# A change to a kernel

A Trainium2 kernel in raw Bass. Each change is traced through the code before it is run; then its result is given, and at the end why.

## The inputs

The reference program's inputs, by name, type and shape:

~~~text
x: float32 [4096, 256]
adj: int32 [4096, 4096]
L0_gnn_W_self: float32 [256, 256]
L0_gnn_b_self: float32 [256]
L0_gnn_W_nb: float32 [256, 256]
L0_gnn_b_nb: float32 [256]
L0_gnn_W_comb: float32 [512, 256]
L0_gnn_b_comb: float32 [256]
L0_ffn_Wg: float32 [256, 8]
L0_ffn_bg: float32 [8]
L0_ffn_W1: float32 [8, 256, 256]
L0_ffn_b1: float32 [8, 256]
L0_ffn_W2: float32 [8, 256, 256]
L0_ffn_b2: float32 [8, 256]
~~~

## The kernel

This version passes the check below. Parts that the changes do not touch are left out, as marked.

~~~python
from contextlib import ExitStack
import concourse.bass as bass
from concourse import mybir
ALU = mybir.AluOpType
ACT = mybir.ActivationFunctionType
AX = mybir.AxisListType
F32 = mybir.dt.float32
F16 = mybir.dt.float16
F8 = mybir.dt.float8e4
I32 = mybir.dt.int32
U32 = mybir.dt.uint32
RED = bass.bass_isa.ReduceOp
P = 128
Q = 32
G = P // Q
EPS = 1e-5
XS = 2.0 ** 11
def gnn_moe_kernel(nc, x, adj, W_self, b_self, W_nb, b_nb, W_comb, b_comb, Wg, bg, W1, b1, W2, b2, out):
    N, D = x.shape
    E, _, H = W1.shape
    NT = N // P
    B = 4
    NG = NT // B
    KT = D // P
    NQ = N // G
    TT = 2 * P
    CAP = N + TT
    ET = -(-((2 * N + E * (TT - 1)) // TT) // B) * B
    DUM = ET - 2 * N // TT
    RW = 2 * D + 2
    assert D == H == 2 * P and N % (G * P) == 0 and E == 8 and B == 4
    xs_dram = nc.dram_tensor("dispatched", (E * CAP + DUM * TT, RW), F16, kind="Internal").ap()
    yp_dram = nc.dram_tensor("pair_out", (2 * N + (E + DUM) * TT, D), F32, kind="Internal").ap()
    x_v = x.rearrange("(g k c e) d -> g k c (e d)", g=G, k=NG, c=Q, e=B)
    out_v = out.rearrange("(g k c e) d -> g k c (e d)", g=G, k=NG, c=Q, e=B)
    adj_v = adj.rearrange("(b k r e) (g j) -> k e g r b j", b=G, k=NG, r=Q, e=B, g=G)
    yp_v = yp_dram[0:2 * N, :].rearrange("(g k c e) d -> g k c (e d)", g=G, k=NG, c=Q, e=2 * B)
    with ExitStack() as ctx:
        def sb(name, shape, dt):
            return ctx.enter_context(nc.sbuf_tensor(name, shape, dt))
        def sem(name):
            return ctx.enter_context(nc.semaphore(name))
        bank = [ctx.enter_context(nc.psum_tensor(f"bank{i}", [P, 512], F32)) for i in range(8)]
        acc = bank[0:2]
        zbank = bank[0:2] + bank[4:6]
        tps = bank[2:4]
        fold = bank[4:6]
        wps = bank[6:8]
        cbank = bank[7]
        lbank, rbank, tbank = bank[4:6], bank[7], bank[6]
        x_sb = sb("x_sb", [P, NT, D], F32)
        rows = sb("rows", [P, NT * RW], F16)
        row16 = rows[:, :].rearrange("p (t d) -> p t d", t=NT)
        self_sb = rows[:, :].bitcast(F32).rearrange("p (t d) -> p t d", t=NT)
        z_flat = sb("z_flat", [P, NT * (D + 1)], F16)
        z_hi = z_flat[:, :].rearrange("p (t d) -> p t d", t=NT)
        z_lo = sb("z_lo", [P, NT, D], F16)
        stage = sb("stage", [P, 4, 2, NQ], I32)
        mask = sb("mask", [P, 2, G, NQ], F8)
        maskT = sb("maskT", [P, 4, G * NQ], F8)
# ... lines 61 to 94 left out
        both = sb("both", [P, B, E], F16)
# ... lines 96 to 119 left out
        shs = sb("shs", [P, E], F32)
        sc2 = sb("sc2", [P, E], F32)
        cntt = sb("cntt", [P, E], F32)
        nti = sb("nti", [P, E], F32)
        cinc = sb("cinc", [P, E], F32)
        coef = sb("coef", [P, E], F32)
        onesE = sb("onesE", [P, E], F32)
        texp = sb("texp", [P, ET], F32)
        tjmp = sb("tjmp", [P, ET], F32)
        padf = sb("padf", [P, E], F32)
        tab = sb("tab", [P, 2, ET], I32)
        padrow = sb("padrow", [P, E], I32)
        pad = sb("pad", [P, 2, 2 * D], F16)
        padn = sb("padn", [P, E + DUM, 2], I32)
        mask16 = mask[:, :, :, :].rearrange("p a b c -> p (a b c)").bitcast(F16)
        wf = mask16[:, 0:4 * KT * D].rearrange("p (q t n) -> p q t n", q=2, t=KT)
        hl = mask16[:, 4 * KT * D:4 * KT * D + 8 * D].rearrange("p (a n) -> p a n", a=4)
        b2_bc = z_flat[:, :].bitcast(F32)[:, 0:E * H].rearrange("p (e n) -> p e n", e=E)
        ring = stage[:, :, :, :].rearrange("p a b c -> p (a b c)").bitcast(F32)
        cuts = [0]
        def cut(n):
            cuts[0] += n
            assert cuts[0] <= 8 * NQ
            return ring[:, cuts[0] - n:cuts[0]]
        wraw = cut(4 * KT * D).rearrange("p (w t n) -> p w t n", w=4, t=KT)
# ... lines 145 to 148 left out
        R = 4
        erow = cut(R * RW).bitcast(F16).rearrange("p (a s n) -> p a s n", a=R, s=2)
        ehid = cut(2 * TT * KT).rearrange("p (a t n) -> p a t n", a=2, t=KT)
        ehl = cut(2 * TT * KT).bitcast(F16).rearrange("p (a q t n) -> p a q t n", a=2, q=2, t=KT)
        exT = cut(2 * TT * KT).bitcast(F16).rearrange("p (a q n) -> p a (q n)", a=2, q=4)
# ... lines 154 to 158 left out
        ysb = self_sb[:, 0:2 * R, 0:D].rearrange("p (a s) n -> p a s n", s=2)
# ... lines 160 to 177 left out
        s_dg, s_ts, s_x1, s_s2, s_ve2, s_rs2, s_rx2 = (sem(n) for n in (
            "degree_chain", "acc_read", "x1_made", "stats2_chain", "variance2", "rstd2", "scale2"))
        s_xh2, s_hi2, s_lo2, s_tp2, s_xT2, s_lgp = (sem(n) for n in (
            "normalised2", "hi2", "lo2", "transposed2", "transposed2_copied", "logits_product"))
        s_lg = sem("logits")
        s_rc, s_both, s_sl, s_rkp, s_slot = (sem(n) for n in ("route_chain", "one_hots", "slot_chain", "ranks", "slots"))
        s_id, s_sc = sem("pair_numbers"), [sem("first_dispatched"), sem("second_dispatched")]
        s_ew, s_emx, s_emr, s_ech, s_es, s_et, s_eh, s_el = (sem(n) for n in (
            "expert_weights_loaded", "expert_max", "expert_max_all", "expert_chain", "expert_scales", "expert_scaled",
            "expert_hi", "expert_lo"))
        s_tot, s_tch, s_tab, s_padw, s_dum = (sem(n) for n in (
            "totals", "table_chain", "tables", "pads_written", "dummies_written"))
        s_wd, s_wx, s_wc, s_wm = sem("logit_gap"), sem("gap_exp"), sem("mix_chain"), sem("mix_weights")
        s_er = [sem(f"expert_rows_loaded{i}") for i in range(R)]
        s_etp, s_exT, s_ehp, s_eg, s_ehi, s_elo, s_eyp, s_ey = (sem(n) for n in (
            "e_transposed", "e_transposed_copied", "e_hidden_product", "e_hidden", "e_hidden_hi", "e_hidden_lo",
            "e_out_product", "e_out"))
        s_ysc = [sem(f"outputs_scattered{i}") for i in range(R)]
        s_yl, s_o1, s_o2, s_out = [sem("pairs_loaded0"), sem("pairs_loaded1")], sem("first_added"), sem("second_added"), sem("out_written")
        class Chain:
            def __init__(self, eng, s, base):
                self.eng, self.s, self.base, self.n = eng, s, base, 0
            def __call__(self, ins):
                self.n += 1
                ins.then_inc(self.s, 1)
                self.eng.wait_ge(self.s, self.base + self.n)
        def flat(a, t):
            return a[:, at(t), :].rearrange("p o n -> p (o n)")
        def spread(a, n=B):
            return a[:, :].rearrange("p (o e) -> p o e", o=1).to_broadcast((P, n, E))
        def at(t, n=1):
            return slice(t, t + n) if isinstance(t, int) else bass.ds(t, n)
        def div(t, u, known, lag, n):
            return (known - lag) // n if known is not None else (B // n) * kreg[0] + (u - lag) // n
        kreg = [None]
        X1, NORM, LOGIT, SCORE, HOT, SLOT = 3, 4, 6, 9, 12, 15
        EMAX, ESCALE, ESPLIT = 4, 5, 6
        GATE_STEPS = NT + SLOT - B + 1
        def steps(eng, step, peel, end, total=None, tail=0):
            total = NT if total is None else total
            for t in range(B * peel):
                step(t, t, t)
            with eng.Fori(peel, total // B - tail) as k:
                kreg[0] = k
                for e in range(B):
                    step(B * k + e, e, None)
            for t in range(total - B * tail, end):
                step(t, t, t)
        def live(known, lag, total=None):
            total = NT if total is None else total
            return known is None or 0 <= known - lag < total
        def write_pads(eng, to, n, s):
            to = to.rearrange("(p s) n -> p s n", s=2)
            eng.dma_start(to[:, :, 0:2 * D], pad[:, :, :]).then_inc(s, 16)
            eng.dma_start(to[:, :, 2 * D:RW].bitcast(I32).rearrange("p s o -> p (s o)"), padn[:, n, :],
                          allow_slow_non_contiguous=True).then_inc(s, 16)
        def apart(eng):
            eng.nop(nofuse=True)
        block = ctx.enter_context(nc.Block())
        @block.sync
        def _(sp):
            def load_x(k, s):
                for g in range(G):
                    sp.dma_start(x_sb[Q * g:Q * g + Q, B * k:B * k + B, :].rearrange("p e d -> p (e d)"),
                                 x_v[g, k]).then_inc(s, 16)
            load_x(0, s_x[0])
            for w, m in enumerate((W_self, W_nb)):
                sp.dma_start(wraw[:, w], m.rearrange("(t p) n -> p t n", p=P)).then_inc(s_w, 16)
            sp.dma_start(wraw[:, 2:4].rearrange("p w t n -> p (w t) n"),
                         W_comb.rearrange("(t p) n -> p t n", p=P)).then_inc(s_w, 16)
            for k in range(1, NG):
                load_x(k, s_x[min(k, 3)])
            def load_adj(t, u, known):
                for h in range(2):
                    s = 2 * (u % 2) + h
                    if known is None or known >= 2:
                        sp.wait_ge((s_mD, s_mA)[h], t - 1)
                    for g in range(G):
                        if known is not None:
                            src = adj_v[t // B, t % B, g]
                        else:
                            src = adj_v[bass.ds(kreg[0], 1), u, g].rearrange("o r b j -> (o r) b j")
                        sp.dma_start(stage[Q * g:Q * g + Q, s], src[:, 2 * h:2 * h + 2, :]).then_inc(s_adj[s], 16)
            sp.wait_ge(s_cp, 1)
            sp.wait_ge(s_wf, 2)
            steps(sp, load_adj, 1, NT)
            sp.wait_ge(s_pad, 2)
            sp.wait_ge(s_tab, 2)
            for e in range(E):
                row = sp.value_load(padrow[0:1, e:e + 1], min_val=0, max_val=E * CAP - TT)
                write_pads(sp, xs_dram[bass.ds(row, TT), :], e, s_padw)
            sp.wait_ge(s_padw, 32 * E)
            sp.wait_ge(s_dum, 32 * DUM)
            for c in range(2):
                sp.wait_ge(s_sc[c], 16 * NT)
            def load_rows(t, u, known):
                a = u % R
                if known is None or known >= R:
                    sp.wait_ge(s_ysc[a], 32 * div(t, u, known, 0, R))
                row = sp.value_load(tab[0:1, 0, at(t)], min_val=0, max_val=E * CAP + (DUM - 1) * TT)
                sp.dma_start(erow[:, a], xs_dram[bass.ds(row, TT), :].rearrange("(p s) n -> p s n", s=2)).then_inc(s_er[a], 16)
            steps(sp, load_rows, 1, ET, ET)
            for a in range(R):
                sp.wait_ge(s_ysc[a], 32 * (ET // R))
            def load_pairs(k, par, first):
                if not first:
                    sp.wait_ge(s_o2, B * (k - 1))
                    apart(sp)
                for g in range(G):
                    src = yp_v[g, k] if first else yp_v[g, at(k)].rearrange("o c n -> (o c) n")
                    sp.dma_start(yin[Q * g:Q * g + Q, par].rearrange("p e k n -> p (e k n)"), src).then_inc(s_yl[par], 16)
            for k in range(2):
                load_pairs(k, k, True)
            with sp.Fori(1, NG // 2) as kk:
                for par in range(2):
                    load_pairs(2 * kk + par, par, False)
            sp.wait_ge(s_out, 16 * G * NG)
        @block.gpsimd
        def _(pool):
            gp = nc.gpsimd
            pool.dma_start(bcol[:, 0, :], b_self.rearrange("(t p) -> p t", p=P), allow_slow_non_contiguous=True).then_inc(s_small, 16)
            pool.dma_start(bcol[:, 1, :], b_nb.rearrange("(t p) -> p t", p=P), allow_slow_non_contiguous=True).then_inc(s_small, 16)
            pool.dma_start(bc_bc[:, :], b_comb.rearrange("(o n) -> o n", o=1).to_broadcast((P, D))).then_inc(s_small, 16)
            pool.dma_start(bg_bc[:, :], bg.rearrange("(o n) -> o n", o=1).to_broadcast((P, E))).then_inc(s_small, 16)
            pool.dma_start(wg_f[:, :, :], Wg.rearrange("(t p) n -> p t n", p=P)).then_inc(s_small, 16)
            gp.iota(diff[:, :], [[1, P]], base=0, channel_multiplier=-1).then_inc(s_io, 1)
            gp.memset(mhalf[:, :], -0.5).then_inc(s_io, 1)
            small = dict(channel_multiplier=0, allow_small_or_imprecise_dtypes=True)
            gp.iota(iota8[:, :], [[1, E]], base=0, **small).then_inc(s_io, 1)
            gp.iota(region[:, :], [[CAP, E]], base=0, **small).then_inc(s_io, 1)
            for g in range(G):
                pool.wait_ge(s_io, 4 + g)
                gp.iota(pid[Q * g:Q * g + Q, :, :], [[2 * P, NG], [2, B], [1, 2]], base=2 * NQ * g,
                        channel_multiplier=2 * B).then_inc(s_io, 1)
            pool.wait_ge(s_io, 8)
            gp.memset(pad[:, :, :], 0.0).then_inc(s_pad, 1)
            gp.iota(padn[:, :, :], [[TT, E + DUM], [1, 2]], base=2 * N, channel_multiplier=2).then_inc(s_pad, 1)
            def rstd(k):
                pool.wait_ge(s_ve, k + 1)
                gp.tensor_tensor(rs[:, 0, B * k:B * k + B], ve[:, 0, B * k:B * k + B], mhalf[:, :], ALU.pow).then_inc(s_rs, 1)
            rstd(0)
            pool.wait_ge(s_fmx, 2)
            gp.partition_all_reduce(fmr[:, :], fmx[:, :], P, RED.absmax).then_inc(s_fmr, 1)
            for k in range(1, NG):
                rstd(k)
            for e in range(E):
                pool.dma_start(b1c[:, e, :], b1[e].rearrange("(t p) -> p t", p=P), allow_slow_non_contiguous=True).then_inc(s_b12, 16)
            pool.wait_ge(s_pad, 2)
            for q in range(DUM):
                write_pads(pool, xs_dram[E * CAP + q * TT:E * CAP + (q + 1) * TT, :], E + q, s_dum)
            def expert_load(k):
                if k:
                    pool.wait_ge(s_el, 2 * k)
                for w, m in enumerate((W1, W2)):
                    pool.dma_start(wst[:, w], m[k].rearrange("(t p) n -> p t n", p=P)).then_inc(s_ew, 16)
            def expert_max(k):
                pool.wait_ge(s_emx, k + 1)
                gp.partition_all_reduce(emr[:, :], emx[:, :], P, RED.absmax).then_inc(s_emr, 1)
            def expert_scale(k):
                pool.wait_ge(s_es, k + 1)
                for w in range(2):
                    gp.tensor_scalar(wst[:, w], wst[:, w], s12[:, w:w + 1], None, ALU.mult).then_inc(s_et, 1)
            def expert_split(k):
                pool.wait_ge(s_et, 2 * k + 2)
                for w in range(2):
                    gp.tensor_copy(w12[:, k, w, 0], wst[:, w]).then_inc(s_eh, 1)
                pool.wait_ge(s_eh, 2 * k + 2)
                for w in range(2):
                    gp.tensor_tensor(w12[:, k, w, 1], wst[:, w], w12[:, k, w, 0], ALU.subtract).then_inc(s_el, 1)
            def numbers(k, c):
                gp.tensor_copy(self_sb[:, B * k:B * k + B, D:D + 1].bitcast(I32), pid[:, B * k:B * k + B, c:c + 1]).then_inc(s_id, 1)
            def dispatch(k, c):
                if c == 0:
                    pool.wait_ge(s_lo2, B * k + B)
                    pool.wait_ge(s_hi2, B * k + B)
                    pool.wait_ge(s_slot, k + 1)
                else:
                    pool.wait_ge(s_sc[0], 16 * B * (k + 1))
                numbers(k, c)
                pool.wait_ge(s_id, 2 * k + c + 1)
                for t in range(B * k, B * k + B):
                    gp.indirect_dma_start(
                        out=xs_dram[:, :], out_offset=bass.IndirectOffsetOnAxis(ap=slot[:, t, c:c + 1], axis=0),
                        in_=self_sb[:, t, :].bitcast(F16), in_offset=None).then_inc(s_sc[c], 16)
            expert_load(0)
            for s in range(GATE_STEPS + 1):
                if 0 <= s - X1 < NT:
                    t = s - X1
                    pool.wait_ge(s_ve2, t + 1)
                    gp.tensor_tensor(rs[:, 1, t:t + 1], ve[:, 1, t:t + 1], mhalf[:, 0:1], ALU.pow).then_inc(s_rs2, 1)
                for lag, part in ((EMAX, expert_max), (ESCALE, expert_scale), (ESPLIT, expert_split)):
                    if 0 <= s - lag < NT and (s - lag) % B == 0:
                        part((s - lag) // B)
                        if part is expert_split and s - lag + B < NT:
                            expert_load((s - lag) // B + 1)
                if s == NT + X1:
                    pool.wait_ge(s_mm, NT)
                    gp.iota(q256[:, :, :], [[0, E], [TT, N // TT]], base=0, **small).then_inc(s_iot, 1)
                    gp.iota(tio[:, :, :], [[1, ET], [0, E]], base=0, **small).then_inc(s_iot, 1)
                    pool.dma_start(b2_bc[:, :, :].rearrange("p e n -> p (e n)"),
                                   b2.rearrange("(o e) n -> o (e n)", o=1).to_broadcast((P, E * H))).then_inc(s_b2, 16)
                if s >= SLOT and s % B == SLOT % B:
                    dispatch((s - SLOT) // B, 0)
                if s > SLOT and s % B == (SLOT + 1) % B:
                    dispatch((s - SLOT) // B, 1)
            def scatter(t, u, known):
                pool.wait_ge(s_ey, t + 1)
                apart(pool)
                for s in range(2):
                    gp.indirect_dma_start(
                        out=yp_dram[:, :], out_offset=bass.IndirectOffsetOnAxis(
                            ap=erow[:, u % R, s, 2 * D:RW].bitcast(I32), axis=0),
                        in_=ysb[:, u % R, s, :], in_offset=None).then_inc(s_ysc[u % R], 16)
            steps(pool, scatter, 0, ET, ET)
        @block.scalar
        def _(act):
            sc = nc.scalar
            def setup_step(t, u, known):
                if live(known, 0):
                    if known is None or known >= 2:
                        act.wait_ge(s_lo, t - 1)
                    act.wait_ge(s_nb, div(t, u, known, 0, B) + 1)
                    sc.activation(xh[:, u % 2, :], flat(x_sb, t), ACT.Identity, bias=nbx[:, at(t)],
                                  scale=rs[:, 0, at(t)]).then_inc(s_xh, 1)
                    if known is None or known >= 4:
                        act.wait_ge(s_tp, t - 3)
                    act.wait_ge(s_xh, t + 1)
                    sc.copy(hl[:, u % 4, 0:D], xh[:, u % 2, :]).then_inc(s_hi, 1)
                if live(known, 2):
                    act.wait_ge(s_tp, t - 1)
                    if known is None or known >= 6:
                        act.wait_ge(s_zp, t - 5)
                    sc.copy(xT[:, (u - 2) % 4, :], tp16[(u - 2) % 2]).then_inc(s_xT, 1)
                if live(known, 4):
                    act.wait_ge(s_zp, t - 3)
                    sc.mul(z_hi[:, at(t - 4), 0:D].rearrange("p o d -> p (o d)"), zbank[(u - 4) % 4][:, D:2 * D],
                           2.0 ** -19).then_inc(s_zhi, 1)
            steps(act, setup_step, 2, NT + 4)
            def main_step(t, u, known):
                if live(known, 0):
                    s = 2 * (u % 2) + 1
                    act.wait_ge(s_adj[s], 64 * (div(t, u, known, 0, 2) + 1))
                    if known is None or known >= 2:
                        act.wait_ge(s_T, t - 1)
                    apart(act)
                    sc.activation(mask[:, u % 2, 2:4, :], stage[:, s], ACT.Sigmoid, bias=m100[:, 0:1], scale=200.0,
                                  saturate=False).then_inc(s_mA, 1)
                if live(known, NORM):
                    act.wait_ge(s_xh2, t - NORM + 1)
                    sc.copy(row16[:, at(t - NORM), 0:D].rearrange("p o d -> p (o d)"), xh[:, (u - NORM) % 2, :]).then_inc(s_hi2, 1)
                if live(known, LOGIT):
                    act.wait_ge(s_tp2, t - LOGIT + 1)
                    if known is None or known - LOGIT >= 4:
                        act.wait_ge(s_lgp, t - LOGIT - 3)
                    sc.copy(xT[:, (u - LOGIT) % 4, :], tps[(u - LOGIT) % 2][:, :]).then_inc(s_xT2, 1)
            act.wait_ge(s_cst, 1)
            act.wait_ge(s_zp, NT)
            steps(act, main_step, 3, NT + LOGIT)
            act.wait_ge(s_wd, 1)
            sc.activation(wexp[:, :], wdif[:, :], ACT.Exp).then_inc(s_wx, 1)
            def expert_step(t, u, known):
                ex = act.value_load(tab[0:1, 1, at(t)], min_val=0, max_val=E - 1)
                act.wait_ge(s_ehp, t + 1)
                if known is None or known >= 2:
                    act.wait_ge(s_elo, t - 1)
                for h in range(KT):
                    sc.activation(ehid[:, u % 2, h, :], acc[u % 2][:, TT * h:TT * h + TT], ACT.Gelu,
                                  bias=b1c[:, bass.ds(ex, 1), h], scale=sc1[:, bass.ds(ex, 1)]).then_inc(s_eg, 1)
                act.wait_ge(s_eg, 2 * t + 2)
                if known is None or known >= 2:
                    act.wait_ge(s_eyp, t - 1)
                sc.activation(ehl[:, u % 2, 0].rearrange("p t n -> p (t n)"), ehid[:, u % 2].rearrange("p t n -> p (t n)"),
                              ACT.Copy, scale=shs[:, bass.ds(ex, 1)]).then_inc(s_ehi, 1)
            act.wait_ge(s_tab, 2)
            act.wait_ge(s_b12, 16 * E)
            steps(act, expert_step, 1, ET, ET)
            with act.Fori(0, NG) as k:
                act.wait_ge(s_o2, B * k + B)
                for g in range(G):
                    act.dma_start(out_v[g, bass.ds(k, 1)].rearrange("o c n -> (o c) n"),
                                  x_sb[Q * g:Q * g + Q, bass.ds(B * k, B), :].rearrange("p e d -> p (e d)")).then_inc(s_out, 16)
        @block.vector
        def _(dve):
            v = nc.vector
            def stats_a(k):
                for e in range(B):
                    v.bn_stats(st6[:, 0, e, :], flat(x_sb, B * k + e)).then_inc(s_st, 1)
                dve.wait_ge(s_st, 2 * B * k + B)
                for e in range(B):
                    if e == 0:
                        apart(dve)
                    v.bn_aggr(mv[:, e, :], st6[:, 0, e, :]).then_inc(s_st, 1)
                dve.wait_ge(s_st, 2 * B * (k + 1))
                v.tensor_scalar(ve[:, 0, at(B * k, B)], mv[:, :, 1],
                                EPS, XS ** -2, ALU.add, ALU.mult).then_inc(s_ve, 1)
            def stats_b(k):
                dve.wait_ge(s_rs, k + 1)
                v.scalar_tensor_tensor(nbx[:, at(B * k, B)], mv[:, :, 0],
                                       -1.0, rs[:, 0, at(B * k, B)], ALU.mult, ALU.mult).then_inc(s_nb, 1)
            def powers(ch, out_, inv, mx):
                ch(v.tensor_scalar(mx, mx, 1e-30, None, ALU.max))
                ch(v.tensor_scalar(out_.bitcast(U32), mx.bitcast(U32), 0x7F800000, None, ALU.bitwise_and))
                ch(v.reciprocal(inv, out_))
# ... lines 481 to 503 left out
            dve.wait_ge(s_wsum, KT)
            v.tensor_reduce(fmx[:, 0:1], wsum[:, :, :].rearrange("p t n -> p (t n)"), AX.X, ALU.max, apply_absolute_value=True).then_inc(s_fmx, 1)
            v.tensor_reduce(fmx[:, 1:2], wg_f[:, :, :].rearrange("p t n -> p (t n)"), AX.X, ALU.max, apply_absolute_value=True).then_inc(s_fmx, 1)
            dve.wait_ge(s_cp, 1)
            v.tensor_tensor(const_bc[:, :], cbank[:, 0:D], bc_bc[:, :], ALU.add).then_inc(s_cb, 1)
# ... lines 509 to 541 left out
            def main_step(t, u, known):
# ... lines 543 to 549 left out
                if live(known, X1):
                    j, p, r = t - X1, acc[(u - X1) % 2], (u - X1) % 4
                    dve.wait_ge(s_mm, j + 1)
                    v.tensor_scalar(sdeg[:, r:r + 1], p[:, D:D + 1], 1.0, scw[:, 4:5], ALU.max, ALU.mult).then_inc(s_dg, 1)
                if live(known, 0):
                    s = 2 * (u % 2)
                    dve.wait_ge(s_adj[s], 64 * (div(t, u, known, 0, 2) + 1))
                    apart(dve)
                    v.tensor_scalar(mask[:, u % 2, 0:2, :], stage[:, s], 0.0, None, ALU.is_gt, saturate=False).then_inc(s_mD, 1)
# ... lines 559 to 569 left out
                if live(known, X1):
                    dve.wait_ge(s_ts, j + 1)
                    v.scalar_tensor_tensor(flat(x_sb, j), tsum[:, r % 2, :], 0.0, flat(x_sb, j), ALU.max, ALU.add).then_inc(s_x1, 1)
                if live(known, 0):
                    dve.wait_ge(s_mD, t + 1)
# ... lines 575 to 600 left out
            def expert_max(k):
                dve.wait_ge(s_ew, 32 * (k + 1))
                dve.wait_ge(s_b12, 16 * E)
                for w in range(2):
                    v.tensor_reduce(emx[:, w:w + 1], wst[:, w].rearrange("p t n -> p (t n)"), AX.X, ALU.max, apply_absolute_value=True)
                v.tensor_reduce(emx[:, 2:3], flat(b1c, k), AX.X, ALU.max, apply_absolute_value=True).then_inc(s_emx, 1)
            def expert_scales(k):
                dve.wait_ge(s_emr, k + 1)
                ch = Chain(dve, s_ech, 4 * k)
                v.tensor_copy(ecl[:, 0:2], emr[:, 0:2])
                ch(v.scalar_tensor_tensor(ecl[:, 2:3], emr[:, 0:1], float(D), emr[:, 2:3], ALU.mult, ALU.add))
                powers(ch, ep2[:, :], ein[:, :], ecl[:, :])
                v.tensor_scalar(sc1[:, at(k)], ep2[:, 0:1], 2.0 ** -14 / XS, None, ALU.mult)
                v.tensor_scalar(shs[:, at(k)], ein[:, 2:3], 2.0 ** 14, None, ALU.mult)
                v.scalar_tensor_tensor(sc2[:, at(k)], ep2[:, 2:3], 2.0 ** -28, ep2[:, 1:2], ALU.mult, ALU.mult)
                v.tensor_scalar(s12[:, :], ein[:, 0:2], 2.0 ** 14, None, ALU.mult).then_inc(s_es, 1)
# ... lines 617 to 639 left out
            HN = 6 + B - 1
            def slots(k):
                dve.wait_ge(s_rkp, k + 1)
                ch = Chain(dve, s_sl, 3 * k)
                ch(v.tensor_tensor(rk[:, :, :], rbank[:, 0:B * E].rearrange("p (b e) -> p b e", b=B), spread(region), ALU.add))
                for c in range(2):
                    last = v.tensor_tensor(pick[:, c], hot[:, c], rk[:, :, :], ALU.mult)
                ch(last)
                ch(v.tensor_reduce(slotf[:, :, :], pick[:, :, :, :], AX.X, ALU.add))
                v.tensor_copy(slot[:, at(B * k, B), :].rearrange("p t c -> p c t"), slotf[:, :, :]).then_inc(s_slot, 1)
# ... lines 650 to 657 left out
            ch(v.tensor_scalar(coef[:, :], nti[:, :], -float(TT), float(CAP), ALU.mult, ALU.add))
            ch(v.tensor_tensor(tge[:, :, :], tio[:, :, :], spread(cinc, ET), ALU.is_ge))
            ch(v.tensor_tensor(tgc[:, :, :], tge[:, :, :], spread(coef, ET), ALU.mult))
            ch(v.tensor_reduce(tjmp[:, :], tgc[:, :, :], AX.X, ALU.add))
            ch(v.tensor_reduce(texp[:, :], tge[:, :, :], AX.X, ALU.add))
            v.scalar_tensor_tensor(tab[:, 0, :], tio[:, :, 0], float(TT), tjmp[:, :], ALU.mult, ALU.add)
            v.tensor_scalar(tab[:, 1, :], texp[:, :], float(E - 1), None, ALU.min).then_inc(s_tab, 1)
            v.tensor_tensor(padrow[:, :], cntt[:, :], region[:, :], ALU.add).then_inc(s_tab, 1)
            v.tensor_tensor(wdif[:, :], m12[:, :, 1], m12[:, :, 0], ALU.subtract).then_inc(s_wd, 1)
            dve.wait_ge(s_wx, 1)
            ch(v.tensor_scalar(wden[:, :], wexp[:, :], 1.0, None, ALU.add))
            ch(v.reciprocal(wts[:, 0, :], wden[:, :]))
            v.tensor_tensor(wts[:, 1, :], wexp[:, :], wts[:, 0, :], ALU.mult).then_inc(s_wm, 1)
            def expert_step(t, u, known):
                if live(known, 0, ET):
                    dve.wait_ge(s_etp, t + 1)
                    if known is None or known >= 2:
                        dve.wait_ge(s_ehp, t - 1)
                    v.tensor_copy(exT[:, u % 2, :], etp16[u % 2]).then_inc(s_exT, 1)
                if live(known, 3, ET):
                    j, a = t - 3, (u - 3) % R
                    ex = dve.value_load(tab[0:1, 1, at(j)], min_val=0, max_val=E - 1)
                    dve.wait_ge(s_eyp, j + 1)
                    if known is None or known - 3 >= R:
                        dve.wait_ge(s_ysc[a], 32 * div(t, u, known, 3, R))
                    v.scalar_tensor_tensor(ysb[:, a, :, :], fold[(u - 3) % 2][:, :].rearrange("p (s n) -> p s n", s=2),
                                           sc2[:, bass.ds(ex, 1)], b2_bc[:, bass.ds(ex, 1), :].to_broadcast((P, 2, H)),
                                           ALU.mult, ALU.add).then_inc(s_ey, 1)
                if live(known, 1, ET):
                    j, r = t - 1, (u - 1) % 2
                    ex = dve.value_load(tab[0:1, 1, at(j)], min_val=0, max_val=E - 1)
                    dve.wait_ge(s_ehi, j + 1)
                    v.scalar_tensor_tensor(ehl[:, r, 1].rearrange("p t n -> p (t n)"), ehid[:, r].rearrange("p t n -> p (t n)"),
                                           shs[:, bass.ds(ex, 1)], ehl[:, r, 0].rearrange("p t n -> p (t n)"),
                                           ALU.mult, ALU.subtract).then_inc(s_elo, 1)
            dve.wait_ge(s_b2, 16)
            steps(dve, expert_step, 2, ET + 3, ET)
            def combine(k, kk, par):
                dve.wait_ge(s_yl[par], 16 * G * (kk + 1))
                for e in range(B):
                    t = B * k + e
                    v.scalar_tensor_tensor(flat(x_sb, t), yin[:, par, e, 0, :], wts[:, 0, at(t)], flat(x_sb, t), ALU.mult, ALU.add).then_inc(s_o1, 1)
                for e in range(B):
                    t = B * k + e
                    dve.wait_ge(s_o1, B * (k + 1))
                    v.scalar_tensor_tensor(flat(x_sb, t), yin[:, par, e, 1, :], wts[:, 1, at(t)], flat(x_sb, t), ALU.mult, ALU.add).then_inc(s_o2, 1)
# ... lines 704 to 708 left out
        def _(pe):
            mm = nc.tensor.matmul
            PARTS = ((0, 0), (1, 0), (0, 1))
            pe.wait_ge(s_idt, 1)
            pe.wait_ge(s_w, 48)
            for w in range(2):
                for kt in range(KT):
                    for dt in range(KT):
                        last = nc.tensor.transpose(wps[w][:, kt * D + dt * P:kt * D + dt * P + P],
                                                   wraw[:, w, dt, kt * P:kt * P + P], identf[:, :])
                last.then_inc(s_wtp, 1)
            pe.wait_ge(s_wtc, 2)
            for dt in range(KT):
                for w in range(2):
                    for kt in range(KT):
                        last = mm(fold[dt][:, w * D:w * D + D], wT[:, w, kt, dt * P:dt * P + P], wraw[:, 2 + w, kt, :],
                                  start=(kt == 0), stop=(kt == KT - 1))
            last.then_inc(s_fold, 1)
            pe.wait_ge(s_bb, 2 * KT)
            for w in range(2):
                for kt in range(KT):
                    last = mm(cbank[:, 0:D], bbig[:, w, kt, :], wraw[:, 2 + w, kt, :],
                              start=(w + kt == 0), stop=(w + kt == KT))
            last.then_inc(s_cp, 1)
            def setup_step(t, u, known):
                if live(known, 1):
# ... lines 735 to 738 left out
                    for q in range(2 * KT):
                        last = nc.tensor.transpose(b_[:, q * P:q * P + P], hl[:, (u - 1) % 4, q * P:q * P + P], ident[:, :])
                    last.then_inc(s_tp, 1)
                if live(known, 3):
                    pe.wait_ge(s_xT, t - 2)
# ... lines 744 to 746 left out
                    for xp, wp in PARTS:
                        for kt in range(KT):
                            last = mm(zbank[(u - 3) % 4][:, :], xT[:, (u - 3) % 4, (xp * KT + kt) * P:(xp * KT + kt + 1) * P],
                                      wf[:, wp, kt, :], start=(n == 0), stop=(n == 3 * KT - 1))
                            n += 1
                    last.then_inc(s_zp, 1)
            pe.wait_ge(s_idt, 2)
            pe.wait_ge(s_wf, 2)
            pe.wait_ge(s_wsum, KT)
            steps(pe, setup_step, 2, NT + 3)
            def neighbours(u, half):
                n = NT // 2
                for i in range(n * half, n * half + n):
                    a = maskT8[u % 4][:, i // B, :, i % B]
                    mm(acc[u % 2][:, 0:D + 1], a, z_hi[:, i, :], start=(i == 0), stop=False)
                    last = mm(acc[u % 2][:, 0:D], a, z_lo[:, i, :], start=False, stop=(i == NT - 1))
                return last
            def main_step(t, u, known):
# ... lines 765 to 770 left out
                if live(known, NORM):
# ... lines 772 to 775 left out
                    for q in range(2 * KT):
                        last = mm(tps[(u - NORM) % 2][:, q * P:q * P + P],
                                  row16[:, at(j), q * P:q * P + P].rearrange("p o d -> p (o d)"), ident[:, :],
                                  start=True, stop=True)
                    last.then_inc(s_tp2, 1)
                if live(known, 0):
                    neighbours(u, 1).then_inc(s_mm, 1)
                if live(known, LOGIT):
# ... lines 784 to 788 left out
                    for xp, wp in PARTS:
                        for kt in range(KT):
                            last = mm(lbank[(u - LOGIT) % 2][:, 0:E], xT[:, (u - LOGIT) % 4, (xp * KT + kt) * P:(xp * KT + kt + 1) * P],
                                      wg_s[:, wp, kt, :], start=(n == 0), stop=(n == 3 * KT - 1))
                            n += 1
                    last.then_inc(s_lgp, 1)
                if u % B == HOT % B and live(known, HOT):
                    k = div(t, u, known, HOT, B)
                    pe.wait_ge(s_both, k + 1)
                    mm(rbank[:, 0:B * E], upper[:, :], both[:, :, :].rearrange("p b e -> p (b e)"), start=True, stop=False)
                    mm(rbank[:, 0:B * E], ones[:, :], base[:, 0:B, :].rearrange("p b e -> p (b e)"), start=False, stop=True).then_inc(s_rkp, 1)
            pe.wait_ge(s_self, NT)
            pe.wait_ge(s_zlo, NT)
            pe.wait_ge(s_xT, NT)
            pe.wait_ge(s_cst, 4)
            pe.wait_ge(s_wf, 4)
            pe.wait_ge(s_cb, 1)
            steps(pe, main_step, 3, NT + HOT - B + 1)
            mm(tbank[:, 0:E], ones[:, :], base[:, B, :], start=True, stop=True).then_inc(s_tot, 1)
            def expert_step(t, u, known):
                if live(known, 0, ET):
                    a = u % R
                    pe.wait_ge(s_er[a], 16 * (div(t, u, known, 0, R) + 1))
                    if known is None or known >= 2:
                        pe.wait_ge(s_exT, t - 1)
                    for q in range(2 * KT):
                        for s in range(2):
                            last = nc.tensor.transpose(etp16[u % 2][:, q * TT + s * P:q * TT + s * P + P],
                                                       erow[:, a, s, q * P:q * P + P], ident[:, :])
                    last.then_inc(s_etp, 1)
                if live(known, 1, ET):
                    j, r = t - 1, (u - 1) % 2
                    ex = pe.value_load(tab[0:1, 1, at(j)], min_val=0, max_val=E - 1)
                    pe.wait_ge(s_exT, j + 1)
                    if known is None or known - 1 >= 2:
                        pe.wait_ge(s_eg, 2 * j - 2)
                    for h in range(KT):
                        n = 0
                        for xp, wp in PARTS:
                            for kt in range(KT):
                                w = w12[:, bass.ds(ex, 1), 0, wp, kt, h * P:h * P + P].rearrange("p o n -> p (o n)")
                                last = mm(acc[r][:, h * TT:h * TT + TT], w, exT[:, r, (xp * KT + kt) * TT:(xp * KT + kt + 1) * TT],
                                          start=(n == 0), stop=(n == 3 * KT - 1))
                                n += 1
                    last.then_inc(s_ehp, 1)
                if live(known, 2, ET):
                    j, r = t - 2, (u - 2) % 2
                    ex = pe.value_load(tab[0:1, 1, at(j)], min_val=0, max_val=E - 1)
                    pe.wait_ge(s_elo, j + 1)
                    if known is None or known - 2 >= 2:
                        pe.wait_ge(s_ey, j - 1)
                    for s in range(2):
                        n = 0
                        for xp, wp in PARTS:
                            for kt in range(KT):
                                w = w12[:, bass.ds(ex, 1), 1, wp, kt, :].rearrange("p o n -> p (o n)")
                                last = mm(fold[r][:, s * H:s * H + H], ehl[:, r, xp, kt, s * P:s * P + P], w,
                                          start=(n == 0), stop=(n == 3 * KT - 1))
                                n += 1
                    last.then_inc(s_eyp, 1)
            pe.wait_ge(s_tab, 2)
            pe.wait_ge(s_el, 2 * E)
            steps(pe, expert_step, 1, ET + 2, ET)
_INS = ['x', 'adj', 'L0_gnn_W_self', 'L0_gnn_b_self', 'L0_gnn_W_nb', 'L0_gnn_b_nb', 'L0_gnn_W_comb', 'L0_gnn_b_comb',
        'L0_ffn_Wg', 'L0_ffn_bg', 'L0_ffn_W1', 'L0_ffn_b1', 'L0_ffn_W2', 'L0_ffn_b2']
def kernel(**inputs):
# ... lines 855 to 860 left out
    for name in _INS:
        a = _np.ascontiguousarray(inputs[name])
        arrays[f"in_{name}_dram"] = a
        args.append(nc.dram_tensor(f"in_{name}_dram", a.shape, _mybir.dt.from_np(a.dtype), kind="ExternalInput").ap())
    args.append(nc.dram_tensor("out_0_dram", inputs['x'].shape, _mybir.dt.float32, kind="ExternalOutput").ap())
# ... lines 866 to 869 left out
~~~

## The check

Each version is built for the chip and then run in the instruction-level simulator with its race detector on. The run must end, and the outputs must be finite and agree with the reference within bounds. A version can fail by a data race, a semaphore race, a deadlock, NaN or inf, wrong values, a read of memory that it has not written, or a refusal by the build. The simulator fills memory that was never written with NaN and refuses most reads of bytes that still belong to an earlier tile.

## Change 1, to the kernel above

~~~diff
--- before.py
+++ after.py
@@ -42,6 +42,7 @@
             return ctx.enter_context(nc.semaphore(name))
         bank = [ctx.enter_context(nc.psum_tensor(f"bank{i}", [P, 512], F32)) for i in range(8)]
         acc = bank[0:2]
+        hps = bank[0:2] + bank[6:8]
         zbank = bank[0:2] + bank[4:6]
         tps = bank[2:4]
         fold = bank[4:6]
@@ -129,6 +130,7 @@
         padf = sb("padf", [P, E], F32)
         tab = sb("tab", [P, 2, ET], I32)
         padrow = sb("padrow", [P, E], I32)
+        enum = sb("enum", [P, 4, 2], I32)
         pad = sb("pad", [P, 2, 2 * D], F16)
         padn = sb("padn", [P, E + DUM, 2], I32)
         mask16 = mask[:, :, :, :].rearrange("p a b c -> p (a b c)").bitcast(F16)
@@ -189,8 +191,8 @@
             "totals", "table_chain", "tables", "pads_written", "dummies_written"))
         s_wd, s_wx, s_wc, s_wm = sem("logit_gap"), sem("gap_exp"), sem("mix_chain"), sem("mix_weights")
         s_er = [sem(f"expert_rows_loaded{i}") for i in range(R)]
-        s_etp, s_exT, s_ehp, s_eg, s_ehi, s_elo, s_eyp, s_ey = (sem(n) for n in (
-            "e_transposed", "e_transposed_copied", "e_hidden_product", "e_hidden", "e_hidden_hi", "e_hidden_lo",
+        s_etp, s_idc, s_exT, s_ehp, s_eg, s_ehi, s_elo, s_eyp, s_ey = (sem(n) for n in (
+            "e_transposed", "e_numbers_copied", "e_transposed_copied", "e_hidden_product", "e_hidden", "e_hidden_hi", "e_hidden_lo",
             "e_out_product", "e_out"))
         s_ysc = [sem(f"outputs_scattered{i}") for i in range(R)]
         s_yl, s_o1, s_o2, s_out = [sem("pairs_loaded0"), sem("pairs_loaded1")], sem("first_added"), sem("second_added"), sem("out_written")
@@ -231,6 +233,16 @@
             eng.dma_start(to[:, :, 0:2 * D], pad[:, :, :]).then_inc(s, 16)
             eng.dma_start(to[:, :, 2 * D:RW].bitcast(I32).rearrange("p s o -> p (s o)"), padn[:, n, :],
                           allow_slow_non_contiguous=True).then_inc(s, 16)
+        def load_experts(eng, held, lags, t, u, known):
+            kept = {j: r for j, r in held.get("tiles", {}).items() if u > 0}
+            held["tiles"] = {}
+            for lag in lags:
+                if live(known, lag, ET):
+                    held[lag] = kept.get(u - lag)
+                    if held[lag] is None:
+                        held[lag] = eng.value_load(tab[0:1, 1, at(t - lag)], min_val=0, max_val=E - 1)
+                    kept[u - lag] = held[lag]
+            held["tiles"] = {j: r for j, r in kept.items() if j > u - max(lags)}
         def apart(eng):
             eng.nop(nofuse=True)
         block = ctx.enter_context(nc.Block())
@@ -273,7 +285,9 @@
             def load_rows(t, u, known):
                 a = u % R
                 if known is None or known >= R:
-                    sp.wait_ge(s_ysc[a], 32 * div(t, u, known, 0, R))
+                    sp.wait_ge(s_etp, t - R + 1)
+                    sp.wait_ge(s_idc, t - R + 1)
+                    apart(sp)
                 row = sp.value_load(tab[0:1, 0, at(t)], min_val=0, max_val=E * CAP + (DUM - 1) * TT)
                 sp.dma_start(erow[:, a], xs_dram[bass.ds(row, TT), :].rearrange("(p s) n -> p s n", s=2)).then_inc(s_er[a], 16)
             steps(sp, load_rows, 1, ET, ET)
@@ -381,14 +395,23 @@
                 if s > SLOT and s % B == (SLOT + 1) % B:
                     dispatch((s - SLOT) // B, 1)
             def scatter(t, u, known):
-                pool.wait_ge(s_ey, t + 1)
-                apart(pool)
-                for s in range(2):
-                    gp.indirect_dma_start(
-                        out=yp_dram[:, :], out_offset=bass.IndirectOffsetOnAxis(
-                            ap=erow[:, u % R, s, 2 * D:RW].bitcast(I32), axis=0),
-                        in_=ysb[:, u % R, s, :], in_offset=None).then_inc(s_ysc[u % R], 16)
-            steps(pool, scatter, 0, ET, ET)
+                if live(known, 3, ET):
+                    a = (u - 3) % R
+                    pool.wait_ge(s_idc, t - 2)
+                    pool.wait_ge(s_ey, t - 2)
+                    apart(pool)
+                    for s in range(2):
+                        gp.indirect_dma_start(
+                            out=yp_dram[:, :], out_offset=bass.IndirectOffsetOnAxis(ap=enum[:, a, s:s + 1], axis=0),
+                            in_=ysb[:, a, s, :], in_offset=None).then_inc(s_ysc[a], 16)
+                if live(known, 0, ET):
+                    a = u % R
+                    if known is None or known >= R:
+                        pool.wait_ge(s_ysc[a], 32 * div(t, u, known, 0, R))
+                    pool.wait_ge(s_er[a], 16 * (div(t, u, known, 0, R) + 1))
+                    apart(pool)
+                    gp.tensor_copy(enum[:, a, :], erow[:, a, :, 2 * D:RW].bitcast(I32).rearrange("p s o -> p (s o)")).then_inc(s_idc, 1)
+            steps(pool, scatter, 1, ET + 3, ET)
         @block.scalar
         def _(act):
             sc = nc.scalar
@@ -437,11 +460,11 @@
             sc.activation(wexp[:, :], wdif[:, :], ACT.Exp).then_inc(s_wx, 1)
             def expert_step(t, u, known):
                 ex = act.value_load(tab[0:1, 1, at(t)], min_val=0, max_val=E - 1)
-                act.wait_ge(s_ehp, t + 1)
                 if known is None or known >= 2:
                     act.wait_ge(s_elo, t - 1)
                 for h in range(KT):
-                    sc.activation(ehid[:, u % 2, h, :], acc[u % 2][:, TT * h:TT * h + TT], ACT.Gelu,
+                    act.wait_ge(s_ehp, 2 * t + h + 1)
+                    sc.activation(ehid[:, u % 2, h, :], hps[2 * (u % 2) + h][:, 0:TT], ACT.Gelu,
                                   bias=b1c[:, bass.ds(ex, 1), h], scale=sc1[:, bass.ds(ex, 1)]).then_inc(s_eg, 1)
                 act.wait_ge(s_eg, 2 * t + 2)
                 if known is None or known >= 2:
@@ -668,15 +691,16 @@
             ch(v.tensor_scalar(wden[:, :], wexp[:, :], 1.0, None, ALU.add))
             ch(v.reciprocal(wts[:, 0, :], wden[:, :]))
             v.tensor_tensor(wts[:, 1, :], wexp[:, :], wts[:, 0, :], ALU.mult).then_inc(s_wm, 1)
+            expert_of = {}
             def expert_step(t, u, known):
+                load_experts(dve, expert_of, (1, 3), t, u, known)
                 if live(known, 0, ET):
                     dve.wait_ge(s_etp, t + 1)
                     if known is None or known >= 2:
-                        dve.wait_ge(s_ehp, t - 1)
+                        dve.wait_ge(s_ehp, 2 * t - 2)
                     v.tensor_copy(exT[:, u % 2, :], etp16[u % 2]).then_inc(s_exT, 1)
                 if live(known, 3, ET):
-                    j, a = t - 3, (u - 3) % R
-                    ex = dve.value_load(tab[0:1, 1, at(j)], min_val=0, max_val=E - 1)
+                    j, a, ex = t - 3, (u - 3) % R, expert_of[3]
                     dve.wait_ge(s_eyp, j + 1)
                     if known is None or known - 3 >= R:
                         dve.wait_ge(s_ysc[a], 32 * div(t, u, known, 3, R))
@@ -684,8 +708,7 @@
                                            sc2[:, bass.ds(ex, 1)], b2_bc[:, bass.ds(ex, 1), :].to_broadcast((P, 2, H)),
                                            ALU.mult, ALU.add).then_inc(s_ey, 1)
                 if live(known, 1, ET):
-                    j, r = t - 1, (u - 1) % 2
-                    ex = dve.value_load(tab[0:1, 1, at(j)], min_val=0, max_val=E - 1)
+                    j, r, ex = t - 1, (u - 1) % 2, expert_of[1]
                     dve.wait_ge(s_ehi, j + 1)
                     v.scalar_tensor_tensor(ehl[:, r, 1].rearrange("p t n -> p (t n)"), ehid[:, r].rearrange("p t n -> p (t n)"),
                                            shs[:, bass.ds(ex, 1)], ehl[:, r, 0].rearrange("p t n -> p (t n)"),
@@ -805,7 +828,9 @@
             pe.wait_ge(s_cb, 1)
             steps(pe, main_step, 3, NT + HOT - B + 1)
             mm(tbank[:, 0:E], ones[:, :], base[:, B, :], start=True, stop=True).then_inc(s_tot, 1)
+            expert_of = {}
             def expert_step(t, u, known):
+                load_experts(pe, expert_of, (1, 2), t, u, known)
                 if live(known, 0, ET):
                     a = u % R
                     pe.wait_ge(s_er[a], 16 * (div(t, u, known, 0, R) + 1))
@@ -818,22 +843,22 @@
                     last.then_inc(s_etp, 1)
                 if live(known, 1, ET):
                     j, r = t - 1, (u - 1) % 2
-                    ex = pe.value_load(tab[0:1, 1, at(j)], min_val=0, max_val=E - 1)
                     pe.wait_ge(s_exT, j + 1)
                     if known is None or known - 1 >= 2:
                         pe.wait_ge(s_eg, 2 * j - 2)
+                    ex = expert_of[1]
                     for h in range(KT):
                         n = 0
                         for xp, wp in PARTS:
                             for kt in range(KT):
                                 w = w12[:, bass.ds(ex, 1), 0, wp, kt, h * P:h * P + P].rearrange("p o n -> p (o n)")
-                                last = mm(acc[r][:, h * TT:h * TT + TT], w, exT[:, r, (xp * KT + kt) * TT:(xp * KT + kt + 1) * TT],
+                                last = mm(hps[2 * r + h][:, 0:TT], w, exT[:, r, (xp * KT + kt) * TT:(xp * KT + kt + 1) * TT],
                                           start=(n == 0), stop=(n == 3 * KT - 1))
                                 n += 1
-                    last.then_inc(s_ehp, 1)
+                        last.then_inc(s_ehp, 1)
                 if live(known, 2, ET):
                     j, r = t - 2, (u - 2) % 2
-                    ex = pe.value_load(tab[0:1, 1, at(j)], min_val=0, max_val=E - 1)
+                    ex = expert_of[2]
                     pe.wait_ge(s_elo, j + 1)
                     if known is None or known - 2 >= 2:
                         pe.wait_ge(s_ey, j - 1)
~~~

### Trace

1. The hunks, in order.
 - `hps = bank[0:2] + bank[6:8]`: a view of PSUM banks 0, 1, 6, 7.
 - `enum`: new SBUF tensor, [128, 4, 2] I32, 32 bytes per partition.
 - `s_idc`: new semaphore.
 - `load_experts`: loads expert registers and keeps them across steps.
 - `load_rows` (sync): the `s_ysc` wait gives way to `s_etp` and `s_idc` waits.
 - `scatter` (gpsimd): copies the pair numbers from `erow` to `enum`, and scatters at lag 3 from `enum`.
 - Scalar `expert_step`: waits `s_ehp` per half and reads `hps`.
 - Vector `expert_step`: `expert_of`, and `s_ehp` wait 2t-2.
 - Tensor `expert_step`: `expert_of`, writes to `hps`, and `s_ehp` incremented per half.

2. `hps` in use. Tile parity r and half h select `hps[2 * r + h]`: r=0 uses banks 0 and 1, r=1 uses banks 6 and 7. Each half takes 256 fp32, or 1 KiB, inside one bank. Each group has `start=(n == 0)` on its own bank, so no open group shares a zero region. While the scalar engine reads half 0, the tensor engine writes half 1 in a different bank. The Trainium skill (PSUM page) makes two engines in one bank and quadrant a collision, and this layout keeps the pair apart.

3. Reuse of `hps`. Tile j writes after `pe.wait_ge(s_eg, 2 * j - 2)`. Two increments per tile make tile j-2 complete at 2(j-2)+2 = 2j-2. For j=2 this is 2, both Gelu reads of tile 0. For j=9 it is 16, tiles 0 to 7. Reuse is ordered.

4. Do older users of banks 6 and 7 still read when tile 1 writes? `tbank` is bank 6 and `rbank` is bank 7. `slots` reads `rbank` through a `Chain` call that waits for completion, on the vector engine, before the `s_tab` writes. The read of `tbank` is in omitted lines, but the printed table chain consumes its count results, and the tensor engine runs `pe.wait_ge(s_tab, 2)` before any expert tile. Bank 1, now written at tile 0, is behind the same wait.

5. Could `etp16` lie in banks 6 or 7? Its definition is left out. Banks 2 and 3 (`tps`) are the ones no other printed expert use claims. This points to `tps` for `etp16`, but it is only an indication, and nothing printed shows a conflict.

6. Counts of `s_ehp`. `last.then_inc(s_ehp, 1)` now stands inside `for h`, two per tile. The scalar engine waits `2 * t + h + 1`: tile 0 needs 1, 2; tile 5 needs 11, 12; the last needs 2ET-1, 2ET. The vector engine reuses `exT[u % 2]` after `2 * t - 2`, which is both halves of tile t-2. No other printed wait on `s_ehp` keeps the old count. The scalar engine's `s_elo` wait moves before the `s_ehp` wait, but both still precede the first write to `ehid`.

7. `erow` ring. Load t into slot t%4 waits `s_etp >= t-3` and `s_idc >= t-3`. For t=4 both are 1: tile 0 transposed and its numbers copied. Those are the only remaining readers, since the scatter now takes offsets from `enum`. Is dropping `s_ysc` on sync safe? The end still waits `32 * (ET // R)` on each slot before `load_pairs`, so `yp_dram` is complete when read.

8. `s_er[a]` now has two waiters. The tensor engine and gpsimd both wait 16·(t//4+1). The next increment of that slot belongs to load t+4, issued after `s_etp` and `s_idc` show that both waiters went past tile t. No later increment can meet an earlier wait.

9. `enum`. The copy source is `erow[:, a, :, 2 * D:RW]`, [128, 2, 2] F16, bitcast to [128, 2, 1] I32 and merged to [128, 2]; the destination `enum[:, a, :]` is [128, 2]. The byte offset is 1024 within a 1028-byte row, so I32 alignment holds. Both are SBUF, legal for GpSimd. Reader: the scatter of tile t-3 waits `s_idc >= t-2`, so its copy is complete. Does the next copy overwrite offsets in flight? Copy t≥4 waits `s_ysc[a] >= 32 * (t // 4)`. For t=4 that is 32, both scatters of tile 0, issued at step 3; for t=9, slot 1, it is 64, tiles 1 and 5. The slot is free.

10. Trips of `scatter`. Peel 1 covers t=0..3, where lag 3 is live only at t=3. The loop covers 4..ET-1, and the tail ET..ET+2 scatters ET-3..ET-1. In the loop `s_er` uses kreg+1 and `s_ysc` uses kreg, matching step 9. Each slot receives ET/4 pairs of DMAs, equal to the final sync wait. `ysb[a]` is read after `s_ey >= t-2`, and the vector engine refills it only after `s_ysc` for tile j-4.

11. Can the rings deadlock? Gpsimd step t waits for output t-3, produced in vector step t. That step needs row t loaded, which needs `s_idc` for tile t-4, copied in gpsimd step t-4. Tensor step t needs vector work of steps t-2 and t-1 and the start of its own predecessors; vector step t needs `s_eyp` of tile t-3 from tensor step t-1 and the scalar result of tile t-1. Every dependency leads to an earlier step or an earlier part of the same step. No cycle.

12. `load_experts`, vector lags (1, 3), in the loop. u=0 clears the cache and loads keys -1 and -3, keeping -1. u=1 loads 0 and -2, keeping -1 and 0. u=2 loads 1 and reuses -1: t-3 = 4k-1, the value that u=0 loaded as t-1. u=3 loads 2 and reuses 0. The clearing at u=0 stops a value crossing the back edge. Tail: keys 1 and 2 remain, but ET is requested at ET-1 and ET-3, so both load; ET+1 loads ET-2; ET+2 reuses ET-1. Tensor lags (1, 2) behave alike: u=0 loads -1 and -2, u=1 reuses -1. Peeled steps use true t as key.

13. Is the hoisted vector read of `tab` early? The first is at t=1, after step 0 waited `s_etp >= 1`, which the tensor engine signals only after `s_tab >= 2`. The table writes are complete. Holding two values at once relies on each `value_load` having its own register; nothing printed shows them sharing, and their number falls.

14. Forecast: no fault was found. The riskiest access is the next `erow` load with scatters outstanding, closed by the `s_idc` wait together with `enum` and the `s_ysc` wait before its overwrite. Remaining doubt lies in the unseen `etp16` and the longer-held registers. The version should pass.

Verdict before the run: it passes the check (chance of passing: 88 in 100).

### Result

The version passed the check.

## Why change 1 passed

A near version failed with a data race:

~~~text
PsumBankConflict: PSUM bank conflict (core 0): Activation READ(bank0) and the earlier PE WRITE(bank0) both use PSUM bank 0, partitions 0-31, and nothing orders them: the earlier instruction is PE instruction #2753 and engine Activation is only synchronized with PE instructions through #2747.
Prior Instruction I-6088 :  PE Matmult out=[dt.float32@bank0_set+256:[[512, 128], [1, 256]]] in=[dt.float16@stage_set+8464:[[16384, 128], [1, 256]], dt.float16@w12_set:R[PE_tmp_6086][[16384, 128], [1, 128]]] start_tensor_calc=False stop_tensor_calc=True tile_size=(128, 128) tile_position=(0, 0)  update:S[e_hidden_product]++1
[cut]
~~~

From that version to this one:

~~~diff
--- before.py
+++ after.py
@@ -43,4 +43,5 @@
         bank = [ctx.enter_context(nc.psum_tensor(f"bank{i}", [P, 512], F32)) for i in range(8)]
         acc = bank[0:2]
+        hps = bank[0:2] + bank[6:8]
         zbank = bank[0:2] + bank[4:6]
         tps = bank[2:4]
@@ -464,5 +465,5 @@
                 for h in range(KT):
                     act.wait_ge(s_ehp, 2 * t + h + 1)
-                    sc.activation(ehid[:, u % 2, h, :], acc[u % 2][:, TT * h:TT * h + TT], ACT.Gelu,
+                    sc.activation(ehid[:, u % 2, h, :], hps[2 * (u % 2) + h][:, 0:TT], ACT.Gelu,
                                   bias=b1c[:, bass.ds(ex, 1), h], scale=sc1[:, bass.ds(ex, 1)]).then_inc(s_eg, 1)
                 act.wait_ge(s_eg, 2 * t + 2)
@@ -852,5 +853,5 @@
                             for kt in range(KT):
                                 w = w12[:, bass.ds(ex, 1), 0, wp, kt, h * P:h * P + P].rearrange("p o n -> p (o n)")
-                                last = mm(acc[r][:, h * TT:h * TT + TT], w, exT[:, r, (xp * KT + kt) * TT:(xp * KT + kt + 1) * TT],
+                                last = mm(hps[2 * r + h][:, 0:TT], w, exT[:, r, (xp * KT + kt) * TT:(xp * KT + kt + 1) * TT],
                                           start=(n == 0), stop=(n == 3 * KT - 1))
                                 n += 1
~~~

The place easiest to break is the per-half signal. With `last.then_inc(s_ehp, 1)` inside `for h`, the wait `2 * t + h + 1` releases the first Gelu while the tensor engine may still write half 1. `hps[2 * r + h][:, 0:TT]` keeps this right: even tiles use banks 0 and 1, odd tiles banks 6 and 7, so the two halves never share a bank. Reuse two tiles later is held by `pe.wait_ge(s_eg, 2 * j - 2)`.

The near version kept `acc[r][:, h * TT:h * TT + TT]`, both halves in one bank. Its message names a matmul writing bank 0 at `+256` for 256 columns, the `h = 1` half, updating `e_hidden_product`. Activation is ordered only through #2747, six instructions before #2753, and 3 * KT = 6 matmuls make one half. The reading instruction is cut off; it is likely the Gelu of half 0.

The rule, two engines in one PSUM bank and quadrant with nothing ordering them, comes from the message and the Trainium skill's PSUM page, which counts disjoint columns too. The original kernel also kept both halves in one bank, but signalled once, after both, and waited `t + 1` before either read.

The trace in hindsight. The forecast was right. Step 2 decided it: it paired "scalar engine reads half 0" with "tensor engine writes half 1" and put them in different banks, and step 3's counts (2 for tile 2, 16 for tile 9) hold on recounting. Step 14 called the `erow` reload riskiest; the near run shows the halves' shared bank was at least as easy to break. Step 5 on `etp16` was a guess over left-out lines, and step 4 rests partly on omitted reads of `tbank`. The pass settles in the simulator that neither conflicts with banks 6 and 7, and that the kept expert registers of steps 12 and 13 serve; on a chip, not run.

To carry over. When a completion signal is split so that a reader starts on the first part of a PSUM result, check that the parts still being written lie in another bank; disjoint columns of one bank are not enough.
